# A change to a kernel

A Trainium2 kernel in raw Bass. Each change is traced through the code before it is run; then its result is given, and at the end why.

## The inputs

From the reference program:

~~~python
kernel_name = 'mk_gnn_preln_d1_gnn_r8_b2b481'
_drawn_inputs = setup_inputs
def setup_inputs(seed: int=0):
    np.random.seed(seed)
    _w = jnp.asarray
    def _rec_inputs():
        import jax
        import jax.numpy as jnp
        _gk = jax.random.key(seed)
        x = -0.000202 + 1 * jax.random.normal(jax.random.fold_in(_gk, 1), (6250, 128), jnp.float32)
        src = jax.random.randint(jax.random.fold_in(_gk, 2), (200000,), 0, 6250, jnp.int32)
        dst = jnp.minimum((6250 * jax.random.uniform(jax.random.fold_in(_gk, 3), (200000,)) ** 2.0).astype(jnp.int32), 49999)
        _o = jnp.argsort(dst, stable=True)
        src = src[_o]
        dst = dst[_o]
        return (x, src, dst)
    x, src, dst = _rec_inputs()
    def _L0_gnn_setup():
        import jax, jax.numpy as jnp
        import numpy as np
        N = 6250
        DEG = 16
        DIM = 128
        H = 128
        def _lstm_last(seq, w_ih, w_hh, b):
            n = seq.shape[0]
            h_dim = w_hh.shape[1]
            h0 = jnp.zeros((n, h_dim), seq.dtype)
            def step(carry, x_t):
                h, c = carry
                gates = x_t @ w_ih.T + h @ w_hh.T + b
                i, f, g, o = jnp.split(gates, 4, axis=-1)
                c = jax.nn.sigmoid(f) * c + jax.nn.sigmoid(i) * jnp.tanh(g)
                h = jax.nn.sigmoid(o) * jnp.tanh(c)
                return ((h, c), None)
            (h, _), _ = jax.lax.scan(step, (h0, h0), jnp.swapaxes(seq, 0, 1))
            return h
        key = jax.random.key(seed)
        ks = jax.random.split(key, 8)
        x = jax.random.normal(ks[0], (N, DIM), dtype=jnp.float32)
        row = jnp.repeat(jnp.arange(N), DEG)
        col = jax.random.randint(ks[1], (N * DEG,), 0, N)
        edge_index = jnp.stack([row, col]).astype(jnp.int32)
        s = 1.0 / np.sqrt(H)
        w_ih = jax.random.uniform(ks[2], (4 * H, DIM), jnp.float32, -s, s)
        w_hh = jax.random.uniform(ks[3], (4 * H, H), jnp.float32, -s, s)
        b_ih = jax.random.uniform(ks[4], (4 * H,), jnp.float32, -s, s)
        b_hh = jax.random.uniform(ks[5], (4 * H,), jnp.float32, -s, s)
        w_lin = jax.random.uniform(ks[6], (H, H), jnp.float32, -s, s)
        b_lin = jax.random.uniform(ks[7], (H,), jnp.float32, -s, s)
        return {'x': x, 'edge_index': edge_index, 'w_ih': w_ih, 'w_hh': w_hh, 'b_ih': b_ih, 'b_hh': b_hh, 'w_lin': w_lin, 'b_lin': b_lin}
    _L0_gnn_all = _L0_gnn_setup()
    _L0_gnn_in = {k: v for k, v in _L0_gnn_all.items() if k in ('w_ih', 'w_hh', 'b_ih', 'b_hh', 'w_lin', 'b_lin')}
    del _L0_gnn_all
    return {'x': x, 'src': src, 'dst': dst, 'L0_gnn_w_ih': _L0_gnn_in['w_ih'], 'L0_gnn_w_hh': _L0_gnn_in['w_hh'], 'L0_gnn_b_ih': _L0_gnn_in['b_ih'], 'L0_gnn_b_hh': _L0_gnn_in['b_hh'], 'L0_gnn_w_lin': _L0_gnn_in['w_lin'], 'L0_gnn_b_lin': _L0_gnn_in['b_lin']}
def setup_inputs(seed=0):
    import zlib
    import numpy as np
    out = dict(_drawn_inputs(seed))
    spreads = {}
    factors = {'L0_gnn_b_ih': 3.97, 'L0_gnn_b_hh': 4.097}
    for name, (base, spread) in spreads.items():
        noise = np.random.default_rng([zlib.crc32(name.encode()), seed]).standard_normal(out[name].shape)
        drawn = base * np.exp(spread * noise) if base else spread * noise
        out[name] = jnp.asarray(drawn.astype(out[name].dtype))
    for name, factor in factors.items():
        out[name] = (out[name] * factor).astype(out[name].dtype)
    return out
~~~

## The kernel

This version passes the check below.

~~~python
from contextlib import ExitStack
import concourse.bass as bass
from concourse import mybir
F32 = mybir.dt.float32
F32R = mybir.dt.float32r
I32 = mybir.dt.int32
U32 = mybir.dt.uint32
ALU = mybir.AluOpType
ACT = mybir.ActivationFunctionType
P = 128
EPS = 1e-5
FORGET, INPUT, OUTPUT, CAND = range(4)
class Batch:
    def __init__(self, groups, tail_group, n_steps, before):
        self.groups, self.tail_group, self.before = groups, tail_group, before
        self.width = len(groups)
        self.groups_before = sum(b.width for b in before)
        self.full_width = sum(g != tail_group for g in groups)
        self.body = 2 * self.width
        self.passes = n_steps // 2
        past = [(b.width, b.full_width) for b in before]
        self.unit0 = n_steps * sum(w for w, _ in past)
        self.full0 = n_steps * sum(f for _, f in past)
        self.recurrent0 = (n_steps - 1) * sum(w for w, _ in past)
        self.split0 = (n_steps - 1) * sum(f for _, f in past)
    def group(self, k):
        return self.groups[k % self.width]
    def is_tail(self, k):
        return self.group(k) == self.tail_group
    def first_step(self, i, k):
        return isinstance(i, int) and i == 0 and k < self.width
    def last_step(self, i, k):
        return isinstance(i, int) and i == self.passes - 1 and k >= self.width
    def _full(self, k):
        return self.full_width * (k // self.width) + sum(g != self.tail_group for g in self.groups[:k % self.width])
    def units(self, i, k):
        return self.unit0 + self.body * i + k
    def fulls(self, i, k):
        return self.full0 + 2 * self.full_width * i + self._full(k)
    def recurrents(self, i, k):
        return self.recurrent0 + self.body * i + k - self.width
    def splits(self, i, k):
        return self.split0 + 2 * self.full_width * i + self._full(k)
def lstm_gnn(nc, x, steps, w_ih_t, w_hh_t, b_ih, b_hh, w_lin_t, b_lin, out):
    n_nodes, dim = x.shape
    n_steps, _, n_tiles = steps.shape
    hid = w_hh_t.shape[0]
    gates = 4 * hid
    assert dim == P and hid == P and n_tiles == -(-n_nodes // P)
    full_tiles = n_nodes // P
    tail = n_nodes - full_tiles * P
    assert tail > 0 and full_tiles % 4 == 0 and n_steps % 2 == 0 and n_steps >= 6
    TPG = 4
    W = TPG * P
    BIG = full_tiles // TPG
    GROUPS = BIG + 1
    SLOTS = 6
    half = BIG // 2
    first_half = Batch(list(range(half)), BIG, n_steps, [])
    mid = half + half // 2
    second_half = Batch([*range(half, mid), BIG, *range(mid, BIG)], BIG, n_steps, [first_half])
    batches = [first_half, second_half]
    for b in batches:
        assert 2 * b.full_width % SLOTS == 0 and b.full0 % SLOTS == 0 and b.unit0 % 2 == 0
        assert not b.is_tail(0) and not b.is_tail(b.body - 1)
    FIRST = half * TPG
    assert half == SLOTS and mid < BIG and BIG == 2 * half
    n_units = n_steps * GROUPS
    table = nc.dram_tensor("gate_table", (n_nodes, gates), F32, kind="Internal").ap()
    with ExitStack() as ctx:
        def sb(name, shape, dt=F32):
            return ctx.enter_context(nc.sbuf_tensor(name, shape, dt))
        def sem(name):
            return ctx.enter_context(nc.semaphore(name))
        x_sb = sb("x_sb", [P, n_tiles, dim])
        ident = sb("ident", [P, P])
        w_ih_sb = sb("w_ih_sb", [P, gates])
        w_hh_sb = sb("w_hh_sb", [P, gates])
        w_hh_hi = sb("w_hh_hi", [P, gates], F32R)
        w_hh_lo = sb("w_hh_lo", [P, gates], F32R)
        w_lin_sb = sb("w_lin_sb", [P, dim])
        bias2 = sb("bias2", [2, gates])
        ones2 = sb("ones2", [2, P])
        b_lin_row = sb("b_lin_row", [1, dim])
        bias_all = sb("bias_all", [P, gates])
        b_lin_all = sb("b_lin_all", [P, dim])
        bias_cols = sb("bias_cols", [P, 4])
        stats = sb("stats", [P, n_tiles + FIRST, 6])
        moments = sb("moments", [P, n_tiles + FIRST, 2])
        var_eps, root, inv_root, newton, scale, shift = (
            sb(name, [P, n_tiles + FIRST]) for name in ("var_eps", "root", "inv_root", "newton", "scale", "shift"))
        normed = sb("normed", [P, 2, dim])
        feat = sb("feat", [P, 2, P])
        step_idx = sb("step_idx", [P, 2, n_tiles], I32)
        rows = sb("rows", [P, SLOTS, TPG, gates])
        table_rows = rows[:, 0, :, :]
        tail_rows = sb("tail_rows", [P, 2, gates])
        cell = sb("cell", [P, GROUPS + 2, W])
        first_x = cell[:, half:BIG, :].rearrange("p g (j d) -> p (g j) d", d=dim)
        h_hi = sb("h_hi", [P, BIG, W], F32R)
        h_lo = sb("h_lo", [P, BIG, W], F32R)
        sig = sb("sig", [P, 2, 3, W])
        prod = sb("prod", [P, 2, 2, W])
        first_feat = prod[:, :, 0, :]
        tanh_c = sb("tanh_c", [P, 2, W])
        h_full = sb("h_full", [P, 2, W])
        h_tail = sb("h_tail", [P, tail])
        ps = ctx.enter_context(nc.psum_tensor("ps", [P, 8, 512], F32))
        x_loaded = [sem(f"x_loaded{k}") for k in range(5)]
        weights_loaded = sem("weights_loaded")
        biases_loaded = sem("biases_loaded")
        idx_loaded = [sem(f"idx_loaded{s}") for s in range(2)]
        ones_set = sem("ones_set")
        ident_set = sem("ident_set")
        bias_summed = sem("bias_summed")
        bias_copied = sem("bias_copied")
        stats_done = sem("stats_done")
        moments_done = sem("moments_done")
        root_step = sem("root_step")
        sqrt_done = sem("sqrt_done")
        scales_ready = sem("scales_ready")
        w_split = sem("w_split")
        tile_normed = sem("tile_normed")
        tile_transposed = sem("tile_transposed")
        feat_ready = sem("feat_ready")
        table_summed = sem("table_summed")
        table_row_ready = sem("table_row_ready")
        table_stored = [sem(f"table_stored{k}") for k in range(4)]
        residual_ready = sem("residual_ready")
        first_landed = [sem(f"first_landed{k}") for k in range(2)]
        first_normed = sem("first_normed")
        first_transposed = sem("first_transposed")
        first_feat_ready = sem("first_feat_ready")
        rows_landed = [sem(f"rows_landed{k}") for k in range(SLOTS)]
        tail_landed = [sem(f"tail_landed{s}") for s in range(2)]
        rows_used = sem("rows_used")
        tail_used = sem("tail_used")
        gathers_cleared = sem("gathers_cleared")
        cand_summed = sem("cand_summed")
        gates_summed = sem("gates_summed")
        cand_active = sem("cand_active")
        gates_active = sem("gates_active")
        products_done = sem("products_done")
        cell_ready = sem("cell_ready")
        tanh_c_ready = sem("tanh_c_ready")
        h_computed = sem("h_computed")
        h_hi_ready = sem("h_hi_ready")
        h_lo_ready = sem("h_lo_ready")
        projected = sem("projected")
        out_ready = sem("out_ready")
        out_stored = sem("out_stored")
        def width(g):
            return W if g < BIG else tail
        def wait_from_one(eng, s, value):
            if not isinstance(value, int) or value > 0:
                eng.wait_ge(s, value)
        def passes(eng, body):
            for b in batches:
                body(b, 0)
                with eng.Fori(1, b.passes - 1) as i:
                    body(b, i)
                body(b, b.passes - 1)
        def next_unit(b, i, k):
            if k + 1 < b.body:
                return b, i, k + 1
            if not (isinstance(i, int) and i == b.passes - 1):
                return b, i + 1, 0
            return (batches[1], 0, 0) if b is batches[0] else None
        def split_before(b, i, k):
            if k == 0:
                return None if isinstance(i, int) and i == 0 else (b, i - 1, b.body - 1)
            return None if b.is_tail(k - 1) or b.last_step(i, k - 1) else (b, i, k - 1)
        CHUNKS = 4
        CHUNK = full_tiles // CHUNKS
        ROOT_OPS = 6
        assert CHUNK == 12 and CHUNK % 4 == 0
        block = ctx.enter_context(nc.Block())
        @block.sync
        def _(sp):
            xv = x[0:full_tiles * P, :].rearrange("(n p) d -> p n d", p=P)
            for c in range(CHUNKS):
                t0 = c * CHUNK
                sp.dma_start(x_sb[:, t0:t0 + CHUNK, :], xv[:, t0:t0 + CHUNK, :]).then_inc(x_loaded[c], 16)
                if c == 0:
                    sp.dma_start(step_idx[:, 0, :], steps[0:1, :, :].rearrange("a p n -> p (a n)")
                                 ).then_inc(idx_loaded[0], 16)
                    sp.dma_start(x_sb[0:tail, full_tiles, :], x[full_tiles * P:n_nodes, :]
                                 ).then_inc(x_loaded[CHUNKS], 16)
            def store_tile(t, k, n):
                sp.wait_ge(table_row_ready, t + 1)
                sp.dma_start(table[bass.ds(t * P, n), :], table_rows[0:n, k, :]).then_inc(table_stored[k], 16)
            with sp.Fori(0, full_tiles // 4) as c:
                for k in range(4):
                    store_tile(4 * c + k, k, P)
            store_tile(full_tiles, 0, tail)
            def load_steps(b, i):
                for s in range(2):
                    if isinstance(i, int) and i == 0 and s == 0 and not b.before:
                        continue
                    wait_from_one(sp, rows_used, b.fulls(i, b.width * s) - b.full_width)
                    if b.tail_group in b.groups:
                        wait_from_one(sp, tail_used, 2 * i + s - 1)
                    t = 2 * i + s
                    sp.dma_start(step_idx[:, s, :], steps[bass.ds(t, 1), :, :].rearrange("a p n -> p (a n)")
                                 ).then_inc(idx_loaded[s], 16)
            def store_results(b):
                for k, g in enumerate(b.groups):
                    sp.wait_ge(out_ready, b.groups_before + k + 1)
                    n0, t0 = g * W, g * TPG
                    if g < BIG:
                        sp.dma_start(out[n0:n0 + W, :].rearrange("(n p) d -> p n d", p=P), x_sb[:, t0:t0 + TPG, :]
                                     ).then_inc(out_stored, 16)
                    else:
                        sp.dma_start(out[n0:n_nodes, :], x_sb[0:tail, full_tiles, :]).then_inc(out_stored, 16)
            def loads_and_stores(b, i):
                load_steps(b, i)
                if b.before and isinstance(i, int) and i == b.passes - 1:
                    store_results(first_half)
            passes(sp, loads_and_stores)
            store_results(second_half)
            sp.wait_ge(out_stored, 16 * GROUPS)
        @block.gpsimd
        def _(pool):
            pool.memset(ident[:, :], 0.0).then_inc(ident_set, 1)
            pool.wait_ge(ident_set, 1)
            pool.affine_select(out=ident[:, :], in_=ident[:, :], compare_op=ALU.not_equal, fill=1.0,
                               base=0, pattern=[[-1, P]], channel_multiplier=1).then_inc(ident_set, 1)
            pool.wait_ge(idx_loaded[0], 16)
            pool.sem_inc(gathers_cleared, 1)
            for f in range(FIRST):
                pool.indirect_dma_start(
                    first_x[:, f, :], None, x,
                    bass.IndirectOffsetOnAxis(ap=step_idx[:, 0, f:f + 1].bitcast(U32), axis=0),
                ).then_inc(first_landed[f // CHUNK], 16)
            for f in range(FIRST):
                if f % CHUNK == 0:
                    pool.wait_ge(scales_ready, CHUNKS + f // CHUNK + 1)
                col = n_tiles + f
                nc.gpsimd.tensor_scalar(first_x[:, f, :], first_x[:, f, :], scale[:, col:col + 1],
                                        shift[:, col:col + 1], ALU.mult, ALU.add).then_inc(first_normed, 1)
            for k in range(4):
                pool.wait_ge(table_stored[k], 16 * len(range(k, n_tiles, 4)))
            def gather(b, i):
                for k in range(b.body):
                    g, s = b.group(k), k // b.width
                    if not b.before and b.first_step(i, k):
                        continue
                    if k % b.width == 0:
                        pool.wait_ge(idx_loaded[s], 16 * (b.passes * len(b.before) + i + 1))
                        pool.sem_inc(gathers_cleared, 1)
                    if b.is_tail(k):
                        wait_from_one(pool, tail_used, 2 * i + s - 1)
                        pool.sem_inc(gathers_cleared, 1)
                        pool.indirect_dma_start(
                            tail_rows[0:tail, s, :], None, table,
                            bass.IndirectOffsetOnAxis(
                                ap=step_idx[0:tail, s, full_tiles:full_tiles + 1].bitcast(U32), axis=0),
                        ).then_inc(tail_landed[s], 16)
                        continue
                    slot = b.fulls(0, k) % SLOTS
                    if b.before or not isinstance(i, int) or i > 0:
                        pool.wait_ge(rows_used, b.fulls(i, k) - SLOTS + 1)
                    pool.sem_inc(gathers_cleared, 1)
                    for j in range(TPG):
                        pool.indirect_dma_start(
                            rows[:, slot, j, :], None, table,
                            bass.IndirectOffsetOnAxis(
                                ap=step_idx[:, s, g * TPG + j:g * TPG + j + 1].bitcast(U32), axis=0),
                        ).then_inc(rows_landed[slot], 16)
            passes(pool, gather)
        @block.tensor
        def _(pe):
            pe.wait_ge(ones_set, 1)
            pe.wait_ge(biases_loaded, 48)
            nc.tensor.matmul(ps[:, 0, :], ones2[:, :], bias2[:, :], start=True, stop=True)
            nc.tensor.matmul(ps[:, 1, 0:dim], ones2[0:1, :], b_lin_row[:, :], start=True, stop=True)
            for q in range(4):
                last = nc.tensor.matmul(ps[:, 1, dim + q:dim + q + 1], bias2[:, q * hid:(q + 1) * hid],
                                        ones2[:, 0:1], start=False, stop=True, skip_group_check=True)
            last.then_inc(bias_summed, 1)
            def transpose_tile(t, b, n):
                pe.wait_ge(tile_normed, t + 1)
                wait_from_one(pe, feat_ready, t - 1)
                nc.tensor.transpose(ps[:, 2 + b, 0:n], normed[0:n, b, :], ident[0:n, 0:n]
                                    ).then_inc(tile_transposed, 1)
            def table_tile(t, k, n):
                pe.wait_ge(feat_ready, t + 1)
                wait_from_one(pe, table_row_ready, t - 3)
                nc.tensor.matmul(ps[0:n, 4 + k, :], feat[:, k % 2, 0:n], w_ih_sb[:, :], start=True, stop=True
                                 ).then_inc(table_summed, 1)
            def four_tiles(c):
                last = isinstance(c, int) and c == full_tiles // 4 - 1
                for k in range(4):
                    transpose_tile(4 * c + k + 1, (k + 1) % 2, tail if last and k == 3 else P)
                    table_tile(4 * c + k, k, P)
            pe.wait_ge(ident_set, 2)
            pe.wait_ge(weights_loaded, 48)
            transpose_tile(0, 0, P)
            four_tiles(0)
            with pe.Fori(1, full_tiles // 4 - 1) as c:
                four_tiles(c)
            four_tiles(full_tiles // 4 - 1)
            table_tile(full_tiles, 0, tail)
            def transpose_first(k):
                pe.wait_ge(first_normed, TPG * (k + 1))
                if k == 0:
                    pe.wait_ge(bias_copied, 1)
                elif k == 1:
                    pe.wait_ge(table_row_ready, n_tiles)
                else:
                    pe.wait_ge(first_feat_ready, k - 1)
                for j in range(TPG):
                    last = nc.tensor.transpose(ps[:, 4 * (k % 2) + FORGET, j * P:(j + 1) * P],
                                               first_x[:, TPG * k + j, :], ident[:, :])
                last.then_inc(first_transposed, 1)
            def first_products(k):
                base = 4 * (k % 2)
                pe.wait_ge(first_feat_ready, k + 1)
                if k == 0:
                    pe.wait_ge(feat_ready, n_tiles)
                wait_from_one(pe, cand_active, k - 1)
                nc.tensor.matmul(ps[:, base + CAND, :], w_ih_sb[:, CAND * hid:(CAND + 1) * hid],
                                 first_feat[:, k % 2, :], start=True, stop=True).then_inc(cand_summed, 1)
                wait_from_one(pe, gates_active, k - 1)
                for q in (INPUT, OUTPUT):
                    last = nc.tensor.matmul(ps[:, base + q, :], w_ih_sb[:, q * hid:(q + 1) * hid],
                                            first_feat[:, k % 2, :], start=True, stop=True)
                last.then_inc(rows_used, 1)
            def project(b, k, bank):
                g = b.groups[k]
                pe.wait_ge(h_computed, b.units(b.passes - 1, b.width + k) + 1)
                for j in range(TPG if g < BIG else 1):
                    m = P if g < BIG else tail
                    last = nc.tensor.matmul(ps[0:m, bank, j * dim:(j + 1) * dim], cell[:, g, j * P:j * P + m],
                                            w_lin_sb[:, :], start=(j == 0), stop=True, skip_group_check=True)
                last.then_inc(projected, 1)
            def gate_sums(b, i):
                for k in range(b.body):
                    if not b.before and b.first_step(i, k):
                        continue
                    g, s = b.group(k), k // b.width
                    is_tail, first_step = b.is_tail(k), b.first_step(i, k)
                    base, n = 4 * (k % 2), width(g)
                    unit = b.units(i, k)
                    wait_from_one(pe, cand_active, unit - 1)
                    slot = b.fulls(0, k) % SLOTS
                    if is_tail:
                        pe.wait_ge(tail_landed[s], 16 * (i + 1))
                        tiles = [(tail_rows[0:tail, s, :], tail)]
                    else:
                        uses = b.full0 // SLOTS + 2 * b.full_width // SLOTS * i + (b.fulls(0, k) - b.full0) // SLOTS
                        pe.wait_ge(rows_landed[slot], 16 * TPG * uses)
                        tiles = [(rows[:, slot, j, :], P) for j in range(TPG)]
                    for q in (CAND, INPUT, OUTPUT, FORGET):
                        if q == INPUT:
                            wait_from_one(pe, gates_active, unit - 1)
                        if q == FORGET and first_step:
                            continue
                        if q == FORGET and b.before and isinstance(i, int) and i == 0 and k < b.width + 2:
                            pe.wait_ge(out_ready, half - (b.width + 1 - k))
                        for j, (src, m) in enumerate(tiles):
                            last = nc.tensor.matmul(ps[:, base + q, j * P:j * P + m], src[:, q * hid:(q + 1) * hid],
                                                    ident[0:m, 0:m], start=(j == 0), stop=first_step,
                                                    is_transpose=True, skip_group_check=True)
                        if first_step and q == CAND:
                            last.then_inc(cand_summed, 1)
                    last.then_inc(tail_used if is_tail else rows_used, 1)
                    if first_step:
                        if 1 <= k <= half:
                            wait_from_one(pe, out_ready, k - 2)
                            project(first_half, k - 1, base + FORGET)
                        continue
                    if is_tail:
                        pe.wait_ge(h_computed, unit - b.width + 1)
                        for q in (CAND, FORGET, INPUT, OUTPUT):
                            last = nc.tensor.matmul(ps[:, base + q, 0:n], w_hh_sb[:, q * hid:(q + 1) * hid],
                                                    h_tail[:, :], start=False, stop=True, skip_group_check=True)
                            if q == CAND:
                                last.then_inc(cand_summed, 1)
                        last.then_inc(gates_summed, 1)
                        continue
                    pe.wait_ge(h_lo_ready, b.splits(i, k) - b.full_width + 1)
                    for q in (CAND, FORGET, INPUT, OUTPUT):
                        acc = ps[:, base + q, 0:n]
                        hi = w_hh_hi[:, q * hid:(q + 1) * hid]
                        lo = w_hh_lo[:, q * hid:(q + 1) * hid]
                        nc.tensor.matmul(acc, hi, h_hi[:, g, 0:n], start=False, stop=False, skip_group_check=True)
                        nc.tensor.matmul(acc, hi, h_lo[:, g, 0:n], start=False, stop=False, skip_group_check=True)
                        last = nc.tensor.matmul(acc, lo, h_hi[:, g, 0:n], start=False, stop=True,
                                                skip_group_check=True)
                        if q == CAND:
                            last.then_inc(cand_summed, 1)
                    last.then_inc(gates_summed, 1)
            transpose_first(0)
            for k in range(half):
                if k + 1 < half:
                    transpose_first(k + 1)
                first_products(k)
            pe.wait_ge(w_split, 2)
            passes(pe, gate_sums)
            for k in range(second_half.width):
                pe.wait_ge(gates_active, n_units - 1 if k < 4 else n_units)
                project(second_half, k, k)
        @block.scalar
        def _(act):
            act.dma_start(w_ih_sb[:, :], w_ih_t).then_inc(weights_loaded, 16)
            act.dma_start(bias2[0:1, :], b_ih.rearrange("(a n) -> a n", a=1)).then_inc(biases_loaded, 16)
            act.dma_start(bias2[1:2, :], b_hh.rearrange("(a n) -> a n", a=1)).then_inc(biases_loaded, 16)
            act.dma_start(b_lin_row[:, :], b_lin.rearrange("(a n) -> a n", a=1)).then_inc(biases_loaded, 16)
            act.dma_start(w_hh_sb[:, :], w_hh_t).then_inc(weights_loaded, 16)
            act.dma_start(w_lin_sb[:, :], w_lin_t).then_inc(weights_loaded, 16)
            def take_roots(chunk, cols):
                act.wait_ge(root_step, ROOT_OPS * chunk + 1)
                nc.scalar.activation(root[:, cols], var_eps[:, cols], ACT.Sqrt).then_inc(sqrt_done, 1)
            def norm_tile(t, b, n, chunk):
                act.wait_ge(scales_ready, chunk + 1)
                wait_from_one(act, tile_transposed, t - 1)
                col = 0 if n == tail else t + 1
                nc.scalar.activation(normed[0:n, b, :], x_sb[0:n, bass.ds(t, 1), :].rearrange("p a d -> p (a d)"),
                                     ACT.Identity, bias=shift[0:n, bass.ds(col, 1)],
                                     scale=scale[0:n, bass.ds(col, 1)]).then_inc(tile_normed, 1)
            def relu_tile(t, b, n):
                act.wait_ge(tile_transposed, t + 1)
                nc.scalar.activation(feat[:, b, 0:n], ps[:, 2 + b, 0:n], ACT.Relu).then_inc(feat_ready, 1)
            def feature_chunk(c):
                last = c == CHUNKS - 1
                for k in range(CHUNK):
                    t = CHUNK * c + k
                    relu_tile(t, k % 2, P)
                    if not (last and k == CHUNK - 1):
                        tail_next = last and k == CHUNK - 2
                        norm_tile(t + 2, k % 2, tail if tail_next else P,
                                  0 if tail_next else c + (k + 2) // CHUNK)
                    if c == 0 and k == 1:
                        take_roots(1, slice(CHUNK + 1, 2 * CHUNK + 1))
                    if k == 8:
                        take_roots(c + 2, slice(CHUNK * (c + 2) + 1, CHUNK * (c + 3) + 1))
            take_roots(0, slice(0, CHUNK + 1))
            for k in range(2):
                norm_tile(k, k, P, 0)
            for c in range(CHUNKS):
                feature_chunk(c)
            relu_tile(full_tiles, 0, tail)
            def activate_first(k):
                base = 4 * (k % 2)
                act.wait_ge(cand_summed, k + 1)
                wait_from_one(act, products_done, k - 1)
                nc.scalar.activation(cell[:, GROUPS + k % 2, :], ps[:, base + CAND, :], ACT.Tanh,
                                     bias=bias_cols[:, CAND:CAND + 1]).then_inc(cand_active, 1)
                act.wait_ge(rows_used, k + 1)
                wait_from_one(act, h_computed, k - 1)
                for q in (INPUT, OUTPUT):
                    last = nc.scalar.activation(sig[:, k % 2, q, :], ps[:, base + q, :], ACT.Sigmoid,
                                                bias=bias_cols[:, q:q + 1])
                last.then_inc(gates_active, 1)
            def activate_gates(b, i, k):
                if not b.before and b.first_step(i, k):
                    activate_first(k)
                    return
                buf, n, unit = k % 2, width(b.group(k)), b.units(i, k)
                base = 4 * buf
                act.wait_ge(cand_summed, unit + 1)
                wait_from_one(act, products_done, unit - 1)
                nc.scalar.activation(cell[:, GROUPS + buf, 0:n], ps[:, base + CAND, 0:n], ACT.Tanh
                                     ).then_inc(cand_active, 1)
                if not b.first_step(i, k):
                    act.wait_ge(gates_summed, b.recurrents(i, k) + 1)
                elif b.is_tail(k):
                    act.wait_ge(tail_used, 1)
                else:
                    act.wait_ge(rows_used, b.fulls(i, k) + 1)
                wait_from_one(act, h_computed, unit - 1)
                q0 = INPUT if b.first_step(i, k) else FORGET
                nc.scalar.activation(sig[:, buf, q0:CAND, 0:n], ps[:, base + q0:base + CAND, 0:n], ACT.Sigmoid
                                     ).then_inc(gates_active, 1)
            def tanh_cell(b, i, k):
                g, n = b.group(k), width(b.group(k))
                if b.first_step(i, k):
                    act.wait_ge(products_done, b.units(i, k) + 1)
                else:
                    act.wait_ge(cell_ready, b.recurrents(i, k) + 1)
                nc.scalar.activation(tanh_c[:, k % 2, 0:n], cell[:, g, 0:n], ACT.Tanh).then_inc(tanh_c_ready, 1)
            def round_h(b, i, k):
                act.wait_ge(h_computed, b.units(i, k) + 1)
                nc.scalar.activation(h_hi[:, b.group(k), :], h_full[:, b.fulls(0, k) % 2, :], ACT.Copy
                                     ).then_inc(h_hi_ready, 1)
            def activations(b, i):
                if isinstance(i, int) and i == 0 and not b.before:
                    activate_gates(b, 0, 0)
                for k in range(b.body):
                    if following := next_unit(b, i, k):
                        activate_gates(*following)
                    tanh_cell(b, i, k)
                    if split := split_before(b, i, k):
                        round_h(*split)
            passes(act, activations)
        @block.vector
        def _(dve):
            nc.vector.memset(ones2[:, :], 1.0).then_inc(ones_set, 1)
            nc.vector.memset(moments[:, :, :], 1.0).then_inc(moments_done, 1)
            dve.wait_ge(moments_done, 1)
            def row_stats(t, col, n):
                nc.vector.bn_stats(stats[0:n, bass.ds(col, 1), :].rearrange("p a s -> p (a s)"),
                                   x_sb[0:n, bass.ds(t, 1), :].rearrange("p a d -> p (a d)")
                                   ).then_inc(stats_done, 1)
            def row_moments(col, n, taken):
                dve.wait_ge(stats_done, taken)
                nc.vector.bn_aggr(moments[0:n, bass.ds(col, 1), :].rearrange("p a s -> p (a s)"),
                                  stats[0:n, bass.ds(col, 1), :].rearrange("p a s -> p (a s)")
                                  ).then_inc(moments_done, 1)
            def root_op(op, chunk, cols, taken):
                if op == 0:
                    dve.wait_ge(moments_done, taken)
                else:
                    dve.wait_ge(root_step, ROOT_OPS * chunk + op)
                if op == 0:
                    nc.vector.tensor_scalar(var_eps[:, cols], moments[:, cols, 1], EPS, None, ALU.add
                                            ).then_inc(root_step, 1)
                elif op == 1:
                    dve.wait_ge(sqrt_done, chunk + 1)
                    nc.vector.reciprocal(inv_root[:, cols], root[:, cols]).then_inc(root_step, 1)
                elif op == 2:
                    nc.vector.tensor_tensor(newton[:, cols], inv_root[:, cols], inv_root[:, cols], ALU.mult
                                            ).then_inc(root_step, 1)
                elif op == 3:
                    nc.vector.tensor_tensor(root[:, cols], newton[:, cols], var_eps[:, cols], ALU.mult
                                            ).then_inc(root_step, 1)
                elif op == 4:
                    nc.vector.tensor_scalar(newton[:, cols], root[:, cols], -0.5, 1.5, ALU.mult, ALU.add
                                            ).then_inc(root_step, 1)
                elif op == 5:
                    nc.vector.tensor_tensor(scale[:, cols], inv_root[:, cols], newton[:, cols], ALU.mult
                                            ).then_inc(root_step, 1)
                else:
                    nc.vector.scalar_tensor_tensor(out=shift[:, cols], in0=moments[:, cols, 0], scalar=-1.0,
                                                   in1=scale[:, cols], op0=ALU.mult, op1=ALU.mult
                                                   ).then_inc(scales_ready, 1)
            def bias_tile(t, k, n):
                dve.wait_ge(table_summed, t + 1)
                wait_from_one(dve, table_stored[k], 4 * (t - k))
                nc.vector.tensor_tensor(table_rows[0:n, k, :], ps[0:n, 4 + k, :], bias_all[0:n, :], ALU.add
                                        ).then_inc(table_row_ready, 1)
            dve.wait_ge(x_loaded[0], 16)
            for t in range(CHUNK):
                row_stats(t, t + 1, P)
            dve.wait_ge(x_loaded[CHUNKS], 16)
            row_stats(full_tiles, 0, tail)
            for col in range(1, CHUNK + 1):
                row_moments(col, P, col)
            row_moments(0, tail, CHUNK + 1)
            for op in range(ROOT_OPS + 1):
                root_op(op, 0, slice(0, CHUNK + 1), CHUNK + 2)
            dve.wait_ge(x_loaded[1], 16)
            for t in range(CHUNK, 2 * CHUNK):
                row_stats(t, t + 1, P)
            for col in range(CHUNK + 1, 2 * CHUNK + 1):
                row_moments(col, P, col + 1)
            for op in range(ROOT_OPS + 1):
                root_op(op, 1, slice(CHUNK + 1, 2 * CHUNK + 1), 2 * CHUNK + 2)
            dve.wait_ge(bias_summed, 1)
            nc.vector.tensor_copy(bias_all[:, :], ps[:, 0, :])
            nc.vector.tensor_copy(bias_cols[:, :], ps[:, 1, dim:dim + 4])
            nc.vector.tensor_copy(b_lin_all[:, :], ps[:, 1, 0:dim]).then_inc(bias_copied, 1)
            dve.wait_ge(bias_copied, 1)
            for c in range(2, CHUNKS):
                dve.wait_ge(x_loaded[c], 16)
            for c in range(CHUNKS - 2):
                cols = slice(CHUNK * (c + 2) + 1, CHUNK * (c + 3) + 1)
                for k in range(CHUNK):
                    pair = [CHUNK * (c + 2) + 2 * k + e for e in range(2)] if k < CHUNK // 2 else []
                    for t in pair:
                        row_stats(t, t + 1, P)
                    bias_tile(CHUNK * c + k, k % 4, P)
                    for t in pair:
                        row_moments(t + 1, P, t + 2)
                    for op in {6: (0,), 9: (1, 2), 10: (3, 4), 11: (5, 6)}.get(k, ()):
                        root_op(op, c + 2, cols, CHUNK * (c + 3) + 2)
            def first_stats(f):
                nc.vector.bn_stats(stats[:, bass.ds(n_tiles + f, 1), :].rearrange("p a s -> p (a s)"),
                                   first_x[:, bass.ds(f, 1), :].rearrange("p a d -> p (a d)")
                                   ).then_inc(stats_done, 1)
            for k in range(2):
                dve.wait_ge(first_landed[k], 16 * CHUNK)
            for c in range(CHUNKS - 2, CHUNKS):
                f0 = CHUNK * (c - (CHUNKS - 2))
                for k in range(CHUNK):
                    if k < CHUNK // 2:
                        first_stats(f0 + 2 * k)
                        first_stats(f0 + 2 * k + 1)
                    bias_tile(CHUNK * c + k, k % 4, P)
                    if k < CHUNK // 2:
                        for f in (f0 + 2 * k, f0 + 2 * k + 1):
                            row_moments(n_tiles + f, P, n_tiles + f + 1)
                    for op in {7: (0,), 9: (1, 2), 10: (3, 4), 11: (5, 6)}.get(k, ()):
                        root_op(op, c + 2, slice(n_tiles + f0, n_tiles + f0 + CHUNK), n_tiles + f0 + CHUNK + 1)
            bias_tile(full_tiles, 0, tail)
            dve.wait_ge(weights_loaded, 48)
            nc.vector.tensor_copy(w_hh_hi[:, :], w_hh_sb[:, :]).then_inc(w_split, 1)
            dve.wait_ge(w_split, 1)
            nc.vector.tensor_tensor(w_hh_lo[:, :], w_hh_sb[:, :], w_hh_hi[:, :].bitcast(F32), ALU.subtract
                                    ).then_inc(w_split, 1)
            def add_b_lin(g):
                blin = b_lin_all[:, :].rearrange("p (a d) -> p a d", a=1)
                tiles, m = (slice(g * TPG, g * TPG + TPG), P) if g < BIG else (slice(full_tiles, n_tiles), tail)
                count = tiles.stop - tiles.start
                nc.vector.tensor_tensor(x_sb[0:m, tiles, :], x_sb[0:m, tiles, :],
                                        blin[0:m].to_broadcast([m, count, dim]), ALU.add
                                        ).then_inc(residual_ready, 1)
            def relu_first(k):
                dve.wait_ge(first_transposed, k + 1)
                nc.vector.tensor_scalar(first_feat[:, k % 2, :], ps[:, 4 * (k % 2) + FORGET, :], 0.0, None, ALU.max
                                        ).then_inc(first_feat_ready, 1)
            def products(b, i, k):
                g, buf, n = b.group(k), k % 2, width(b.group(k))
                dve.wait_ge(gates_active, b.units(i, k) + 1)
                if b.first_step(i, k):
                    nc.vector.tensor_tensor(cell[:, g, 0:n], sig[:, buf, INPUT, 0:n], cell[:, GROUPS + buf, 0:n],
                                            ALU.mult).then_inc(products_done, 1)
                else:
                    after_first = isinstance(i, int) and i == 0 and k == b.width
                    wait_from_one(dve, cell_ready, b.recurrents(i, k) - (0 if after_first else 1))
                    pair = cell[:, g:GROUPS + buf + 1:GROUPS + buf - g, 0:n]
                    nc.vector.tensor_tensor(prod[:, buf, :, 0:n], sig[:, buf, FORGET:INPUT + 1, 0:n], pair, ALU.mult
                                            ).then_inc(products_done, 1)
            def new_cell(b, i, k):
                g, buf, n = b.group(k), k % 2, width(b.group(k))
                dve.wait_ge(products_done, b.units(i, k) + 1)
                nc.vector.tensor_tensor(cell[:, g, 0:n], prod[:, buf, 0, 0:n], prod[:, buf, 1, 0:n], ALU.add
                                        ).then_inc(cell_ready, 1)
            def new_h(b, i, k):
                g, buf, n = b.group(k), k % 2, width(b.group(k))
                dve.wait_ge(tanh_c_ready, b.units(i, k) + 1)
                if b.last_step(i, k):
                    dst = cell[:, g, 0:n]
                elif b.is_tail(k):
                    dst = h_tail[:, :]
                else:
                    wait_from_one(dve, h_lo_ready, b.splits(i, k) - 1)
                    dst = h_full[:, b.fulls(0, k) % 2, :]
                nc.vector.tensor_tensor(dst, sig[:, buf, OUTPUT, 0:n], tanh_c[:, buf, 0:n], ALU.mult
                                        ).then_inc(h_computed, 1)
            def low_h(b, i, k):
                g = b.group(k)
                dve.wait_ge(h_hi_ready, b.splits(i, k) + 1)
                nc.vector.tensor_tensor(h_lo[:, g, :], h_full[:, b.fulls(0, k) % 2, :], h_hi[:, g, :].bitcast(F32),
                                        ALU.subtract).then_inc(h_lo_ready, 1)
            def residual(b, k, bank):
                g = b.groups[k]
                tiles, m = (slice(g * TPG, g * TPG + TPG), P) if g < BIG else (slice(full_tiles, n_tiles), tail)
                c = tiles.stop - tiles.start
                if k == 0 and not b.before:
                    dve.wait_ge(residual_ready, GROUPS)
                dve.wait_ge(projected, b.groups_before + k + 1)
                nc.vector.tensor_tensor(x_sb[0:m, tiles, :],
                                        ps[0:m, bank, 0:c * dim].rearrange("p (a d) -> p a d", a=c),
                                        x_sb[0:m, tiles, :], ALU.add).then_inc(out_ready, 1)
            def updates(b, i):
                first_pass = isinstance(i, int) and i == 0 and not b.before
                if first_pass:
                    relu_first(0)
                    relu_first(1)
                    products(b, 0, 0)
                for k in range(b.body):
                    if first_pass and k + 2 < half:
                        relu_first(k + 2)
                    following = next_unit(b, i, k)
                    if following:
                        products(*following)
                    new_h(b, i, k)
                    if following and not following[0].first_step(*following[1:]):
                        new_cell(*following)
                    if split := split_before(b, i, k):
                        low_h(*split)
                    if first_pass:
                        add_b_lin(k)
                    if b.before and isinstance(i, int) and i == 0 and 1 <= k <= half:
                        residual(first_half, k - 1, 4 * (k % 2) + FORGET)
                if first_pass:
                    add_b_lin(BIG)
            passes(dve, updates)
            for k in range(second_half.width):
                residual(second_half, k, k)
_OUT = ((6250, 128), "float32")
def kernel(x, src, dst, L0_gnn_w_ih, L0_gnn_w_hh, L0_gnn_b_ih, L0_gnn_b_hh, L0_gnn_w_lin, L0_gnn_b_lin):
    import numpy as np
    import concourse.bacc as bacc
    from concourse.bass_utils import run_bass_kernel_spmd
    x = np.ascontiguousarray(x)
    n, dim = x.shape
    tiles = -(-n // P)
    dst = np.asarray(dst).reshape(n, -1)
    padded = np.zeros((tiles * P, dst.shape[1]), dst.dtype)
    padded[:n] = dst
    steps = np.ascontiguousarray(padded.reshape(tiles, P, -1).transpose(2, 1, 0))
    def reorder(a):
        i, f, g, o = np.split(np.asarray(a), 4, axis=0)
        return np.concatenate([f, i, o, g], axis=0)
    arrays = {
        "x": x,
        "steps": steps,
        "w_ih_t": np.ascontiguousarray(reorder(L0_gnn_w_ih).T),
        "w_hh_t": np.ascontiguousarray(reorder(L0_gnn_w_hh).T),
        "b_ih": reorder(L0_gnn_b_ih),
        "b_hh": reorder(L0_gnn_b_hh),
        "w_lin_t": np.ascontiguousarray(np.asarray(L0_gnn_w_lin).T),
        "b_lin": np.ascontiguousarray(L0_gnn_b_lin),
    }
    nc = bacc.Bacc("TRN2", target_bir_lowering=False, num_devices=1)
    args = [nc.dram_tensor(k, a.shape, mybir.dt.from_np(a.dtype), kind="ExternalInput").ap()
            for k, a in arrays.items()]
    out = nc.dram_tensor("out", _OUT[0], mybir.dt.from_np(np.dtype(_OUT[1])), kind="ExternalOutput").ap()
    lstm_gnn(nc, *args, out)
    r = run_bass_kernel_spmd(nc, [arrays], core_ids=[0])
    return r.results[0]["out"]
~~~

## The check

Each version is built for the chip and then run in the instruction-level simulator with its race detector on. The run must end, and the outputs must be finite and agree with the reference within bounds. A version can fail by a data race, a semaphore race, a deadlock, NaN or inf, wrong values, a read of memory that it has not written, or a refusal by the build. The simulator fills memory that was never written with NaN and refuses most reads of bytes that still belong to an earlier tile.

## Change 1, to the kernel above

~~~diff
--- before.py
+++ after.py
@@ -14,7 +14,6 @@
     def __init__(self, groups, tail_group, n_steps, before):
         self.groups, self.tail_group, self.before = groups, tail_group, before
         self.width = len(groups)
-        self.groups_before = sum(b.width for b in before)
         self.full_width = sum(g != tail_group for g in groups)
         self.body = 2 * self.width
         self.passes = n_steps // 2
@@ -63,6 +62,10 @@
     for b in batches:
         assert 2 * b.full_width % SLOTS == 0 and b.full0 % SLOTS == 0 and b.unit0 % 2 == 0
         assert not b.is_tail(0) and not b.is_tail(b.body - 1)
+    EARLY_UNITS = (0, 1, 4, 5)
+    EARLY = len(EARLY_UNITS)
+    results = [(b, k) for b in batches for k in range(b.width)]
+    assert EARLY <= half and EARLY_UNITS[-1] < second_half.width
     FIRST = half * TPG
     assert half == SLOTS and mid < BIG and BIG == 2 * half
     n_units = n_steps * GROUPS
@@ -203,21 +206,19 @@
                     t = 2 * i + s
                     sp.dma_start(step_idx[:, s, :], steps[bass.ds(t, 1), :, :].rearrange("a p n -> p (a n)")
                                  ).then_inc(idx_loaded[s], 16)
-            def store_results(b):
-                for k, g in enumerate(b.groups):
-                    sp.wait_ge(out_ready, b.groups_before + k + 1)
-                    n0, t0 = g * W, g * TPG
-                    if g < BIG:
-                        sp.dma_start(out[n0:n0 + W, :].rearrange("(n p) d -> p n d", p=P), x_sb[:, t0:t0 + TPG, :]
-                                     ).then_inc(out_stored, 16)
-                    else:
-                        sp.dma_start(out[n0:n_nodes, :], x_sb[0:tail, full_tiles, :]).then_inc(out_stored, 16)
-            def loads_and_stores(b, i):
-                load_steps(b, i)
-                if b.before and isinstance(i, int) and i == b.passes - 1:
-                    store_results(first_half)
-            passes(sp, loads_and_stores)
-            store_results(second_half)
+            def store_result(r):
+                b, k = results[r]
+                g = b.groups[k]
+                sp.wait_ge(out_ready, r + 1)
+                n0, t0 = g * W, g * TPG
+                if g < BIG:
+                    sp.dma_start(out[n0:n0 + W, :].rearrange("(n p) d -> p n d", p=P), x_sb[:, t0:t0 + TPG, :]
+                                 ).then_inc(out_stored, 16)
+                else:
+                    sp.dma_start(out[n0:n_nodes, :], x_sb[0:tail, full_tiles, :]).then_inc(out_stored, 16)
+            passes(sp, load_steps)
+            for r in range(GROUPS):
+                store_result(r)
             sp.wait_ge(out_stored, 16 * GROUPS)
         @block.gpsimd
         def _(pool):
@@ -326,7 +327,8 @@
                     last = nc.tensor.matmul(ps[:, base + q, :], w_ih_sb[:, q * hid:(q + 1) * hid],
                                             first_feat[:, k % 2, :], start=True, stop=True)
                 last.then_inc(rows_used, 1)
-            def project(b, k, bank):
+            def project(r, bank):
+                b, k = results[r]
                 g = b.groups[k]
                 pe.wait_ge(h_computed, b.units(b.passes - 1, b.width + k) + 1)
                 for j in range(TPG if g < BIG else 1):
@@ -357,7 +359,7 @@
                         if q == FORGET and first_step:
                             continue
                         if q == FORGET and b.before and isinstance(i, int) and i == 0 and k < b.width + 2:
-                            pe.wait_ge(out_ready, half - (b.width + 1 - k))
+                            pe.wait_ge(out_ready, 1 + max(r for r, u in enumerate(EARLY_UNITS) if u % 2 == k % 2))
                         for j, (src, m) in enumerate(tiles):
                             last = nc.tensor.matmul(ps[:, base + q, j * P:j * P + m], src[:, q * hid:(q + 1) * hid],
                                                     ident[0:m, 0:m], start=(j == 0), stop=first_step,
@@ -366,9 +368,11 @@
                             last.then_inc(cand_summed, 1)
                     last.then_inc(tail_used if is_tail else rows_used, 1)
                     if first_step:
-                        if 1 <= k <= half:
-                            wait_from_one(pe, out_ready, k - 2)
-                            project(first_half, k - 1, base + FORGET)
+                        if k in EARLY_UNITS:
+                            before = [r for r, u in enumerate(EARLY_UNITS) if u < k and u % 2 == k % 2]
+                            if before:
+                                pe.wait_ge(out_ready, before[-1] + 1)
+                            project(EARLY_UNITS.index(k), base + FORGET)
                         continue
                     if is_tail:
                         pe.wait_ge(h_computed, unit - b.width + 1)
@@ -398,9 +402,12 @@
                 first_products(k)
             pe.wait_ge(w_split, 2)
             passes(pe, gate_sums)
-            for k in range(second_half.width):
-                pe.wait_ge(gates_active, n_units - 1 if k < 4 else n_units)
-                project(second_half, k, k)
+            for r in range(EARLY, GROUPS):
+                place = r - EARLY
+                pe.wait_ge(gates_active, n_units - 1 if place < 4 else n_units)
+                if place >= 8:
+                    pe.wait_ge(out_ready, r - 7)
+                project(r, place % 8)
         @block.scalar
         def _(act):
             act.dma_start(w_ih_sb[:, :], w_ih_t).then_inc(weights_loaded, 16)
@@ -644,13 +651,14 @@
                 dve.wait_ge(h_hi_ready, b.splits(i, k) + 1)
                 nc.vector.tensor_tensor(h_lo[:, g, :], h_full[:, b.fulls(0, k) % 2, :], h_hi[:, g, :].bitcast(F32),
                                         ALU.subtract).then_inc(h_lo_ready, 1)
-            def residual(b, k, bank):
+            def residual(r, bank):
+                b, k = results[r]
                 g = b.groups[k]
                 tiles, m = (slice(g * TPG, g * TPG + TPG), P) if g < BIG else (slice(full_tiles, n_tiles), tail)
                 c = tiles.stop - tiles.start
-                if k == 0 and not b.before:
+                if r == 0:
                     dve.wait_ge(residual_ready, GROUPS)
-                dve.wait_ge(projected, b.groups_before + k + 1)
+                dve.wait_ge(projected, r + 1)
                 nc.vector.tensor_tensor(x_sb[0:m, tiles, :],
                                         ps[0:m, bank, 0:c * dim].rearrange("p (a d) -> p a d", a=c),
                                         x_sb[0:m, tiles, :], ALU.add).then_inc(out_ready, 1)
@@ -673,13 +681,13 @@
                         low_h(*split)
                     if first_pass:
                         add_b_lin(k)
-                    if b.before and isinstance(i, int) and i == 0 and 1 <= k <= half:
-                        residual(first_half, k - 1, 4 * (k % 2) + FORGET)
+                    if b.before and isinstance(i, int) and i == 0 and k - 1 in EARLY_UNITS:
+                        residual(EARLY_UNITS.index(k - 1), 4 * ((k - 1) % 2) + FORGET)
                 if first_pass:
                     add_b_lin(BIG)
             passes(dve, updates)
-            for k in range(second_half.width):
-                residual(second_half, k, k)
+            for r in range(EARLY, GROUPS):
+                residual(r, (r - EARLY) % 8)
 _OUT = ((6250, 128), "float32")
 def kernel(x, src, dst, L0_gnn_w_ih, L0_gnn_w_hh, L0_gnn_b_ih, L0_gnn_b_hh, L0_gnn_w_lin, L0_gnn_b_lin):
     import numpy as np
~~~

### Trace

1. The diff, hunk by hunk.
 - `Batch` loses `groups_before`.
 - `EARLY_UNITS = (0, 1, 4, 5)`, `EARLY` = 4, `results` (13 pairs) and an assert are new.
 - SP: all stores of `x_sb` move after `passes(sp, load_steps)`; semaphores `out_ready`, `out_stored`.
 - PE `project(r, bank)`: same reads of `cell` and `w_lin_sb`, indexed by result number.
 - PE `gate_sums`: the FORGET wait on `out_ready` changes its value, and early projections move from units 1..6 to units 0, 1, 4, 5 (banks 0 and 4).
 - PE tail: results 4..12 go to banks `place % 8`, with an `out_ready` wait at place 8.
 - DVE `residual(r, bank)`; its early calls sit at `k - 1 in EARLY_UNITS`; the late loop covers results 4..12.

2. Constants. There are 200000 / 6250 = 32 steps, 48 full tiles and a tail of 106. BIG = 12, GROUPS = 13, half = 6, mid = 9. `first_half` holds groups 0..5. `second_half` holds [6, 7, 8, 12, 9, 10, 11], so its width is 7, body 14 and unit0 = 32 * 6 = 192. n_units = 416. The asserts read 4 <= 6 and 5 < 7, and both hold. Every use of `groups_before` lay in `store_results` and `residual`, and both are rewritten, so no stale name remains.

3. SP stores. Is anything waiting for them? `out_stored` is waited on only by SP at the end, for 16 * 13. The removed block's waits were its `out_ready` waits, and `store_result` repeats them as `r + 1` for r = 0..12. Result r is always the r-th DVE increment, in program order: early 0..3, then 4..12. An `x_sb` range is not rewritten after its residual. This closes.

4. Early projections on PE: are the banks free? At k = 0 (unit 192) the projection writes bank 0. Its FORGET region was last read by the sigmoid of unit 190. `wait_from_one(pe, gates_active, unit - 1)` asks for 191, meaning units 0..190 are done. At k = 1 the value 192 covers unit 191 and bank 4. The operand wait `h_computed, b.units(b.passes - 1, b.width + k) + 1` gives 187, 188, 189, 190 for r = 0..3. At k = 4, `before` = [0] and the wait is `out_ready` >= 1; at k = 5, `before` = [1] and the wait is 2. Banks 0 and 4 are therefore read before they are overwritten. The `start=(j == 0)` flag clears the written-bits of its own bank only. The Trainium skill's PSUM page makes that zero region the 2 KiB bank times the quadrants written, so CAND, INPUT and OUTPUT banks keep theirs. No race here.

5. Does the DVE reach those residuals? DVE iteration k in `updates` runs, in order: `products(*following)` for unit k + 1, `new_h` for k, `new_cell` if the following unit is not a first step, the low split, and then the residual. The call sits under `k - 1 in EARLY_UNITS`, so r = 0 runs in iteration 1, r = 1 in iteration 2, r = 2 in iteration 5 and r = 3 in iteration 6. The banks are 4 * ((k - 1) % 2) = 0, 4, 0, 4, which match the projections. PE at k = 4 needs `out_ready` 1 from iteration 1, whose `products` is for unit k = 2, already summed. PE at k = 5 needs 2 from iteration 2, after `products` of k = 3. PE has already finished that too. Both can be met.

6. The changed FORGET wait applies where `k < b.width + 2`, outside first steps: k = 7 and k = 8 of pass 0. At k = 7 parity is odd; the odd entries are u = 1 (r = 1) and u = 5 (r = 3), so PE waits for `out_ready` >= 4 before the FORGET transposes into bank 4. At k = 8 the even maximum is r = 2, so the value is 3. Who supplies the fourth increment, and can it come before PE finishes k = 7?

7. Following that question. The fourth `out_ready` increment is `residual(3, 4)`, in DVE iteration k = 6 (k - 1 = 5). In that iteration `next_unit(b, 0, 6)` has 7 < 14 and returns (b, 0, 7). So `products(b, 0, 7)` is issued first, and it begins with `dve.wait_ge(gates_active, b.units(i, k) + 1)` = 192 + 7 + 1 = 200. The DVE stream is in order, so the residual lies behind that wait.

8. Who raises `gates_active` to 200? ACT does, in `activate_gates(b, 0, 7)`. Unit 7 is not a first step, so ACT waits `gates_summed` >= `recurrents(0, 7) + 1`. With recurrent0 = 31 * 6 = 186, recurrents = 186 + 7 - 7 = 186, and the wait is 187. That increment is the last recurrent matmul of PE unit k = 7, issued after that unit's FORGET transposes, which stand behind `pe.wait_ge(out_ready, 4)`. The loop is closed: PE waits for `out_ready` 4, the DVE (ahead of residual 3) waits for `gates_active` 200, and ACT waits for `gates_summed` 187 from PE.

9. Can another path break the loop? `out_ready` is incremented only in `residual`, and each residual belongs to DVE. Before r = 3 only r = 0, 1, 2 have run, which gives 3. `gates_active` gets one increment per unit, and units up to k = 6 give 199. `gates_summed` counts one per recurrent unit: 186 from the first batch, and the 187th belongs to k = 7. None of the three values is reachable otherwise.

10. Checking the old placement against the same arithmetic. It waited `half - (b.width + 1 - k)` = 5 at k = 7, and residual 4 ran in iteration 5, before iteration 6 asked for the products of unit 7. At k = 8 it waited for 6, supplied in iteration 6, before `products` of unit 8 in iteration 7. The change delays each residual by one iteration relative to its projecting unit, and unit 5's residual now falls in iteration 6. At k = 8 the new value 3 comes from iteration 5, so that half is satisfiable.

11. The late projections. Places 0..3 use banks 0..3 after `gates_active` 415, which covers unit 414, the last reader of those banks. Places 4..7 use banks 4..7 after 416. Place 8 (r = 12) reuses bank 0 after `out_ready` >= 5, which is residual 4's read of bank 0. Cells 4 and 5 are not rewritten by the second batch, whose groups are 6..12. These places hold, though the run does not get to them.

12. Weighing. The banks, result order and late loop show no race. The circular wait of steps 6 to 8 does not depend on timing: it holds on every schedule, at step 1 of the second batch, unit k = 7. The forecast is that PE, ACT and DVE stop there for ever, with Pool and SP stalling behind them.

Verdict before the run: it deadlocks (chance of passing: 2 in 100).

### Result

The version deadlocked.

~~~text
DeadlockException: Deadlock detected!
simulate(): machine quiescent with 37 timeline(s) still parked — deadlock:
  core 0 I-168: parked on SemWait { wait: SyncWait { sync_type: semaphore, id: 142, ant_name: Some("rows_used"), wait_mode: sem_ge_reg, wait_value: None, wait_reg: Some("SP_tmp_165") }, receive_overhead_ns: 0 }
  core 0 I-2686: parked on SemWait { wait: SyncWait { sync_type: semaphore, id: 156, ant_name: Some("out_ready"), wait_mode: sem_ge_imm, wait_value: Some(4), wait_reg: None }, receive_overhead_ns: 29 }
~~~

## Trying a fix

Steps 6 to 8 found it. `out_ready` with value 4 is PE's FORGET wait at unit k = 7. `rows_used` through `SP_tmp_165` is SP stalled in `load_steps`. Only two of 37 timelines are printed. Residual 3 must precede `products` of unit 7.

~~~diff
--- before.py
+++ after.py
@@ -682,6 +682,6 @@
                     if first_pass:
                         add_b_lin(k)
-                    if b.before and isinstance(i, int) and i == 0 and k - 1 in EARLY_UNITS:
-                        residual(EARLY_UNITS.index(k - 1), 4 * ((k - 1) % 2) + FORGET)
+                    if b.before and isinstance(i, int) and i == 0 and k in EARLY_UNITS:
+                        residual(EARLY_UNITS.index(k), 4 * (k % 2) + FORGET)
                 if first_pass:
                     add_b_lin(BIG)
~~~

Residuals 0 to 3 now run in iterations 0, 1, 4 and 5. The fourth follows `products` of unit 6, a first step, so `out_ready` 4 needs nothing from unit 7. Each projection precedes its residual's preceding `products` unit or directly waits only on earlier `h_computed` counts, so no new loop appears. Banks 0, 4, 0, 4 still match and the order is unchanged. The remaining risk is the late loop, which has not yet run; its bank and count arithmetic holds. Chance of passing: 93 in 100.

The patched version passed the check.

The pass confirms that the cycle is gone and that the late loop ends clean; the patched version was not run on a chip. It cures the fault, giving up one iteration of slack between projection and residual. By the code, issuing the residual ahead of `products(*following)` would also serve; that form was not run.

The forecast's second alternative, "directly waits only on earlier `h_computed` counts", does not hold for units 4 and 5, which also wait for `out_ready` 1 and 2 before projecting. Its first alternative holds for all four, and residuals 0 and 1 supply those counts in iterations 0 and 1.

## Why change 1 failed

The rule comes from the code: an in-order stream must raise a count before it reaches a wait that depends on that count. Before the change each early residual ran in the DVE iteration of its projecting unit, so it stood behind the `products` of the next unit at most. A chip would hang too: the Trainium skill's hang page lists an unsatisfiable set of semaphore waits as a cause.

The trace in hindsight. The forecast before the run was right, and steps 6 to 8 decided it. One link is inexact: step 8's "ACT waits `gates_summed` >= `recurrents(0, 7) + 1`". For unit 7 ACT stops earlier, at `act.wait_ge(cand_summed, unit + 1)` = 200. That increment also follows PE's FORGET transposes, so the cycle stands. The printed message shows PE's wait; the waits of ACT and the DVE are not among its lines and rest on the code.

Recounted and true: `recurrent0` 186, `gates_active` 199 before unit 7, and the old wait of 5 met in iteration 5.

The patched version keeps the moved stores, the early projections and the late banks, and its pass agrees with steps 3, 4 and 11 in the simulator. Step 10's shift by one iteration is what the patch takes back. No second fault showed.

To carry over. When a change moves a PSUM drain to a later iteration of an in-order engine stream, check which waits now precede it there. If one needs a unit whose matmuls wait for that very drain's increment, the kernel deadlocks.
